# A change to a kernel

A Trainium2 kernel in raw Bass. Each change is traced through the code before it is run; then its result is given, and at the end why.

## The inputs

The reference program's inputs, by name, type and shape:

~~~text
x: float32 [3125, 256]
src: int32 [50000]
dst: int32 [50000]
L0_gnn_W1: float32 [3, 256, 256]
L0_gnn_b1: float32 [3, 256]
L0_gnn_W2: float32 [3, 256, 256]
L0_gnn_b2: float32 [3, 256]
L0_gnn_eps: float32 [3]
L0_gnn_gamma: float32 [3, 256]
L0_gnn_beta: float32 [3, 256]
L0_mix_w_qkv: float32 [256, 768]
L0_mix_b_qkv: float32 [768]
L0_mix_norm_g: float32 [256]
L0_mix_norm_b: float32 [256]
L0_mix_w_fc1: float32 [256, 768]
L0_mix_b_fc1: float32 [768]
L0_mix_w_fc2: float32 [768, 256]
L0_mix_b_fc2: float32 [256]
L0_ffn_router_w: float32 [8, 256]
L0_ffn_w1: float32 [8, 256, 256]
L0_ffn_b1: float32 [8, 256]
L0_ffn_w2: float32 [8, 256, 256]
L0_ffn_b2: float32 [8, 256]
~~~

## The kernel

This version passes the check below. Parts that the changes do not touch are left out, as marked.

~~~python
import math
import concourse.bass as bass
from concourse import mybir
from contextlib import ExitStack
def pipelined(eng, steps, count, unroll=2, head=2):
    lag = max(l for l, _ in steps)
    start = -(-(lag + head) // unroll) * unroll
    end = count // unroll * unroll
    def peeled(i):
        for l, fn in steps:
            if 0 <= i - l < count:
                fn(i - l, (i - l) % unroll, (i - l) // unroll)
# ... lines 13 to 26 left out
def graph_block_kernel(nc, x, src, dst, gW1, gb1, gW2, gb2, geps, ggamma, gbeta,
# ... lines 28 to 37 left out
    N, D = x.shape
# ... lines 39 to 41 left out
    F = w_fc1.shape[1]
    P = 125
    NT = N // P
    KD = D // 128
    KF = F // 128
# ... lines 47 to 61 left out
    GROUPS = [(sum(TOKEN_GROUPS[:g]), n) for g, n in enumerate(TOKEN_GROUPS)]
# ... lines 63 to 70 left out
    with ctx:
# ... lines 72 to 109 left out
        half = take(128, 1)
# ... lines 111 to 172 left out
        gT = take(128, 2, KF, P)
# ... lines 174 to 177 left out
        fc2 = take(128, KF, D)
        ngcol = take(128, KD)
        nbcol = take(128, KD)
        bf1 = take(128, KF)
        b1p = take(128, KF)
# ... lines 183 to 265 left out
        bank = [ctx.enter_context(nc.psum_tensor(f"bank{i}", [128, 512], fp32)) for i in range(8)]
# ... lines 267 to 275 left out
        m_mv, m_rs, m_hm, m_res, m_hT, m_hTs = sem("m_mv"), sem("m_rs"), sem("m_hm"), sem("m_res"), sem("m_hT"), sem("m_hTs")
        m_f1, m_g, m_f2, m_out = sem("m_f1"), sem("m_g"), sem("m_f2"), sem("m_out")
# ... lines 278 to 308 left out
        UNIT_AT = AT[2] + DENSE + 2
        UNITS_A_TURN = 1
# ... lines 311 to 313 left out
        def units_due(turn):
            if turn < UNIT_AT:
                return []
            first = (turn - UNIT_AT) * UNITS_A_TURN
            return list(range(first, first + UNITS_A_TURN)) if turn < TURNS - 1 else list(range(first, NUNIT + 4))
# ... lines 319 to 329 left out
        def f1_bank(t, m):
            return (4 if t % 2 == 0 or t >= AHEAD - 2 else 6) + m // 4
        def f2_bank(t):
            return 3 if t < AHEAD - 2 else 6
        def hT_bank(t):
            return 1 if t < AHEAD else 7
        def rows_of(t):
            return bass.ds(t * P, P)
        def tile_cols(t, n=1):
            return slice(t * P, (t + n) * P)
        def pairs(t, n):
            c = t.shape[1]
            return t.rearrange("p c (a w) -> p c a w", a=1).broadcast_to([128, c, n, 2])
        def in_pairs(t, c):
            n = t.shape[1] // 2
            return t.rearrange("p (a n w) -> p a n w", a=1, w=2).broadcast_to([128, c, n, 2])
        def by_pairs(t, c):
            return t.rearrange("p (c n w) -> p c n w", c=c, w=2)
        def by_tile(col, t):
            return col.rearrange("p (t a) -> p t a", a=1).broadcast_to([P, t, X])
        def by_row(row, n, parts=P):
            return row.rearrange("p (a x) -> p a x", a=1).broadcast_to([parts, n, X])
        def unit_rows(areas, q):
            at = q - unit_base[unit_group[q]]
            return areas[unit_group[q]][at * 128:(at + 1) * 128, :]
        def group_end(t):
            g = group_of[t]
            return g if t == GROUPS[g][0] + GROUPS[g][1] - 1 else None
        def own(eng, s):
            count, at = [0], {}
            def mark(i, k=None):
                count[0] += 1
                at[k] = count[0]
                i.then_inc(s, 1)
                if k is None:
                    eng.wait_ge(s, count[0])
            def after(k):
                eng.wait_ge(s, at[k])
            return mark, after
        X_FIRST = [0, 1, 3, 8, 14, 20]
# ... lines 370 to 376 stand in the diff
        LWN = L * NT
        SM, SX = 14, 32 + 5 * X
        block = ctx.enter_context(nc.Block())
        @block.sync
        def _(sp):
            sp.dma_start(eps8[:, 0:L], geps.rearrange("(a l) -> a l", a=1).broadcast_to([128, L])).then_inc(s_eps, 16)
            def load_x(first, count, nth):
                rows = x[first * P:(first + count) * P, :].rearrange("(t p) d -> p t d", p=P)
                for r in (slice(0, WIDE), slice(WIDE, P)):
                    sp.dma_start(x_all[r, first:first + count, :], rows[r, :, :]).then_inc(x_ld[nth], 16)
            for nth, first in enumerate(X_FIRST):
                load_x(first, (X_FIRST + [NT])[nth + 1] - first, nth)
            sp.dma_start(wqkv[:, :, :], w_qkv.rearrange("(k p) n -> p k n", p=128)).then_inc(s_wld, 16)
            sp.dma_start(bqkv[:, :], b_qkv.rearrange("(a n) -> a n", a=1)).then_inc(s_wld, 16)
            sp.dma_start(bqcol[:, :], b_qkv[0:D].rearrange("(k p) -> p k", p=128)).then_inc(s_wld, 16)
            for r in (slice(0, WIDE), slice(WIDE, P)):
                sp.dma_start(dst_all[r, :], dst.rearrange("(p t) -> p t", p=P)[r, :]).then_inc(w_ld, 16)
            sp.dma_start(fc1[:, :, :], w_fc1.rearrange("(k p) n -> p k n", p=128)).then_inc(f_wld, 16)
            sp.dma_start(nbcol[:, :], norm_b.rearrange("(k p) -> p k", p=128)).then_inc(f_wld, 16)
            sp.dma_start(ngcol[:, :], norm_g.rearrange("(k p) -> p k", p=128)).then_inc(f_wld, 16)
            sp.dma_start(bf1[:, :], b_fc1.rearrange("(k p) -> p k", p=128)).then_inc(f_wld, 16)
            sp.dma_start(fc2[:, :, :], w_fc2.rearrange("(k p) n -> p k n", p=128)).then_inc(f_wld, 16)
            sp.dma_start(bf2[:, :], b_fc2.rearrange("(a n) -> a n", a=1).broadcast_to([P, D])).then_inc(f_wld, 16)
            sp.wait_ge(w_pool, 1)
            sp.dma_start(dst_next[0:P - 1, :], dst[ET:E].rearrange("(p t) -> p t", t=ET)[:, 0:1]).then_inc(w_ld, 16)
            def layer_weights(l):
                done = l * NT
                if l:
                    sp.wait_ge(l_m1, done)
                sp.dma_start(W1[:, :, :], gW1[l, :, :].rearrange("(k p) n -> p k n", p=128)).then_inc(l_w, 16)
                if l:
                    sp.wait_ge(l_re, done)
                sp.dma_start(b1c[:, :], gb1[l, :].rearrange("(k p) -> p k", p=128)).then_inc(l_w, 16)
                if l:
                    sp.wait_ge(l_hb, done)
# ... lines 412 to 429 left out
            def mix_rows(area, first, n):
                return area[first * P:(first + n) * P, :].rearrange("(t p) d -> p t d", p=P)
            for c in range(5):
                sp.wait_ge(m_out, 5 * c + 5)
# ... lines 434 to 526 left out
        def _(pe):
            mm = nc.tensor.matmul
            pe.wait_ge(s_const, 5)
            def gram(t):
                pe.wait_ge(s_xn, t + 1)
                for k in range(KD):
                    i = mm(bank[2 + k][:, k * 128:D + 1], lhsT=hrow[:, t, k * 128:(k + 1) * 128], rhs=hrow[:, t, k * 128:D + 1],
# ... lines 534 to 556 left out
            for k in range(KD):
                mm(bank[4][0:1, k * 128:(k + 1) * 128], lhsT=Gs[:, k, D:D + 1], rhs=ident[:, :], start=True, stop=True)
            nc.tensor.transpose(bank[6][:, 0:128], Gs[:, 0, 128:D], ident[:, :]).then_inc(f_pe, 1)
            T_out = [(bank[2][:, 0:D], slice(0, 128)), (bank[3][:, 0:D], slice(128, D)), (bank[7][0:1, 0:D], slice(D, D + 1))]
            for m in (1, 2, 0):
# ... lines 562 to 564 left out
                for k in range(KD):
                    mm(o, lhsT=Gs[:, k, cols], rhs=wqkv[:, k, 2 * D:3 * D], start=(k == 0), stop=False)
            for m in (1, 2, 0):
                o, cols = T_out[m]
                i = mm(o, lhsT=grow[0:1, cols], rhs=bqkv[0:1, 2 * D:3 * D], start=False, stop=True)
# ... lines 570 to 572 left out
            for a in range(KD):
                for k in range(KD):
                    mm(bank[7][:, a * 128:(a + 1) * 128], lhsT=wqkv[:, k, D + a * 128:D + (a + 1) * 128],
                       rhs=Ts[:, k, a * 128:(a + 1) * 128], start=(k == 0), stop=False)
                i = mm(bank[7][:, a * 128:(a + 1) * 128], lhsT=bqkv[0:1, D + a * 128:D + (a + 1) * 128],
# ... lines 578 to 580 left out
            for m in range(KF):
                for k in range(KD):
                    i = mm(bank[6][:, m:m + 1], lhsT=fc1[:, k, m * 128:(m + 1) * 128], rhs=nbcol[:, k:k + 1],
                           start=(k == 0), stop=(k == KD - 1))
            i.then_inc(f_pe, 1)
            more_T(2)
            pe.wait_ge(f_dve, 6)
            for a in range(KD):
                i = nc.tensor.transpose(bank[5][:, a * 128:(a + 1) * 128], attn[:, a, :], ident[:, :])
            i.then_inc(f_pe, 1)
            more_T(1)
            pe.wait_ge(f_dve, 7)
            for m in range(KD):
                for a in range(KD):
                    mm(bank[2 + m][:, a * 128:(a + 1) * 128], lhsT=wqT[:, a, m * 128:(m + 1) * 128], rhs=attnT[:, a, :],
                       start=True, stop=True)
            for a in range(KD):
                i = mm(bank[4][0:1, a * 128:(a + 1) * 128], lhsT=bqcol[:, a:a + 1], rhs=attnT[:, a, :], start=True, stop=True)
            i.then_inc(f_pe, 1)
            more_T(4)
            pe.wait_ge(f_dve, 9)
            mm(bank[6][0:P, 0:D], lhsT=ones_row[0:1, 0:P], rhs=crow[0:1, :], start=True, stop=True).then_inc(f_pe, 1)
            def mix_count(t):
                if t == T_WIN:
                    pe.wait_ge(w_dve, 1)
                    mm(bank[0][0:1, 0:NT], lhsT=ones_col[:, 0:1], rhs=cnt[:, :], start=True, stop=True).then_inc(w_pe, 1)
            def mix_xf(t):
                pe.wait_ge(s_zT, t + 1)
                if t:
                    pe.wait_ge(m_pre, t)
                for k in range(KD):
                    i = mm(bank[2][0:P, 0:D], lhsT=zT[:, k, tile_cols(t)], rhs=Mw[:, k, :], start=(k == 0), stop=(k == KD - 1))
                i.then_inc(m_xf, 1)
            def mix_hT(t):
                pe.wait_ge(m_hm, t + 1)
                if t:
                    pe.wait_ge(m_hTs, t)
                else:
                    pe.wait_ge(s_zT, NT)
# ... lines 620 to 643 stand in the diff
                        fn(i - lag)
            for i in range(AHEAD):
                mix(i, (mix_f2, F2_LAG), (mix_f1, F1_LAG), (mix_hT, HT_LAG), (mix_xf, 0), (mix_count, 0))
                if i == 0:
                    more_T(4)
                if i == 1:
                    more_T(NT - next_T[0])
            def rank(j):
                pe.wait_ge(b_s4, j + 1)
                if j:
                    pe.wait_ge(b_x, j)
                mm(bank[0][:, 0:KW * NI], lhsT=tri[:, :], rhs=OH[:, j % 2, NI:], start=True, stop=False)
                for k in range(1, KW, 4):
                    i = mm(bank[0][:, k * NI:KW * NI], lhsT=ones16[:, :], rhs=S4[:, j % 2, 0:(KW - k) * NI],
                           start=False, stop=(k + 4 >= KW))
                i.then_inc(b_rank, 1)
            def permute(j):
                pe.wait_ge(b_ov, j + 1)
                pe.wait_ge(b_or, j + 1)
                if j:
                    pe.wait_ge(b_vs, j)
                else:
                    pe.wait_ge(m_hTs, AHEAD)
                for k in range(KW):
                    i = mm(bank[1][:, 0:2 * NI], lhsT=OR[:, k, :], rhs=OV[:, j % 2, k, :], start=(k == 0), stop=(k == KW - 1))
                i.then_inc(b_v, 1)
            def count(j, g):
                n = j * NG + g
                pe.wait_ge(b_g, n + 1)
                if n >= 2:
                    pe.wait_ge(b_ev, n - 1)
                elif n == 0:
                    pe.wait_ge(m_pre, NT)
                else:
                    pe.wait_ge(m_out, AHEAD - 2)
                for ii in range(min(4, NT - 4 * g)):
                    i = mm(bank[2 + n % 2][:, tile_cols(ii)], lhsT=oh[:, n % 2, ii, :], rhs=oh[:, n % 2, 4 + ii, 0:P],
                           start=True, stop=True)
                i.then_inc(b_tab, 1)
            def first_sums(t, g):
# ... lines 684 to 687 left out
                if g == 0:
                    if t == 0:
                        pe.wait_ge(s_lo, NT)
                        pe.wait_ge(m_g, NT)
# ... lines 692 to 694 left out
                for i in range(g * NT // NG, (g + 1) * NT // NG):
                    for part in range(2):
                        ins = mm(bank[4 + f][:, 0:w * P], lhsT=HsA[:, i, part, f * 128:(f + 1) * 128],
# ... lines 698 to 701 left out
            def dense(l, piece):
# ... lines 703 to 705 left out
                if a == 0:
# ... lines 707 to 710 left out
                    elif c < 2:
# ... lines 712 to 715 left out
                for i in range(QUARTERS[a], QUARTERS[a + 1]):
                    for part in range(2):
                        ins = mm(bank[b][:, 0:w * P], lhsT=hs_of(l)[:, i, part, f * 128:(f + 1) * 128],
# ... lines 719 to 722 left out
            def mlp1(l, t):
# ... lines 724 to 731 left out
                else:
                    pe.wait_ge(m_out, NT)
                for m in range(KD):
                    for k in range(KD):
                        i = mm(bank[6][:, tile_cols(m)], lhsT=W1[:, k, m * 128:(m + 1) * 128],
                               rhs=zT[:, k, tile_cols(t)], start=(k == 0), stop=(k == KD - 1))
                i.then_inc(l_m1, 1)
            def mlp2(l, t):
# ... lines 740 to 747 left out
                for k in range(KD):
                    i = mm(bank[7][0:P, 0:D], lhsT=tTs[:, n % 2, k, :], rhs=W2[:, k, :], start=(k == 0), stop=(k == KD - 1))
# ... lines 750 to 773 left out
            def tok_lg(t):
# ... lines 775 to 780 left out
                for k in range(KD):
                    i = mm(bank[5][0:P, 0:X], lhsT=tTt[:, t % 3, k, :], rhs=rwT[:, k, :], start=(k == 0), stop=(k == KD - 1))
                i.then_inc(t_lg, 1)
            def token_ranks(g):
                first, n = GROUPS[g]
# ... lines 786 to 788 left out
                m = picks[:, first * X:(first + n) * X]
                ranks, totals = bank[4][0:P, 0:n * X], bank[4][0:P, n * X:n * X + X]
                mm(ranks, lhsT=trie[0:P, 0:P], rhs=m, start=True, stop=False)
                for back in range(1, n):
                    mm(ranks[:, back * X:], lhsT=ones_e[0:P, 0:P], rhs=m[:, 0:(n - back) * X], start=False, stop=(back == n - 1))
                for i in range(n):
                    ins = mm(totals, lhsT=ones_e[0:P, 0:P], rhs=m[:, i * X:(i + 1) * X], start=(i == 0), stop=(i == n - 1))
                ins.then_inc(r_rk, 1)
            def unit_T(q):
                pe.wait_ge(u_ld[q % XS], 16 * (q // XS + 1))
                if q:
                    pe.wait_ge(u_xT, q)
                else:
                    pe.wait_ge(a_add, 2 * NC * KD)
                for k in range(KD):
                    i = nc.tensor.transpose(bank[0][:, k * 128:(k + 1) * 128], xs[:, q % XS, k * 128:(k + 1) * 128], ident[:, :])
                i.then_inc(u_T, 1)
            def unit_1(q):
                pe.wait_ge(u_xT, q + 1)
                pe.wait_ge(u_w, q + 1)
                if q >= 2:
                    pe.wait_ge(u_g, q - 1)
                for m in range(KD):
                    for k in range(KD):
                        i = mm(bank[1 + q % 2][:, m * 128:(m + 1) * 128], lhsT=wcur[:, q % 3, k * D + m * 128:k * D + (m + 1) * 128],
                               rhs=xT[:, q % 2, k, :], start=(k == 0), stop=(k == KD - 1))
                i.then_inc(u_m1, 1)
            def unit_2(q):
                pe.wait_ge(u_g, q + 1)
                if q >= 2:
                    pe.wait_ge(u_y, q - 1)
                else:
                    pe.wait_ge(l_pre, LWN)
                for k in range(KD):
                    i = mm(bank[(3, 7)[q % 2]][:, 0:D], lhsT=gTe[:, q % 2, k, :], rhs=wcur[:, q % 3, (2 + k) * D:(3 + k) * D],
                           start=(k == 0), stop=(k == KD - 1))
                i.then_inc(u_m2, 1)
            for turn in range(TURNS):
                if 0 <= turn - 2 < NT:
                    permute(turn - 2)
                for g in range(NG):
                    if 0 <= turn - 3 < NT:
# ... lines 831 to 844 stand in the diff
                    if g == 5:
                        for t in due(0, turn - 2):
                            h_T(0, t)
                pieces = pieces_due(turn)
                for l, piece in pieces[:1]:
                    dense(l, piece)
                for t in due(2, turn - 3):
                    tok_T(t)
                for l in (1, 2):
                    for t in due(l, turn - 1):
                        mlp2(l, t)
                for l, piece in pieces[1:]:
                    dense(l, piece)
                for l in range(L):
                    for t in due(l, turn):
                        mlp1(l, t)
                for t in due(1, turn - 2):
                    h_T(1, t)
                for t in due(2, turn - 4):
                    tok_lg(t)
                if turn == AT[1] + 24:
                    pe.wait_ge(g_col, 1)
                    nc.tensor.transpose(bank[4][0:1, 0:128], badcol, ident[:, :]).then_inc(g_row, 1)
                for q in units_due(turn):
                    if q < NUNIT:
                        unit_T(q)
                    if 0 <= q - 1 < NUNIT:
                        unit_1(q - 1)
                    if 0 <= q - 2 < NUNIT:
                        unit_2(q - 2)
                for t in due(2, turn - 5):
                    if group_end(t) is not None:
                        token_ranks(group_end(t))
            pe.wait_ge(g_bad, 1)
            slow = pe.value_load(bad[0:1, 0:1], min_val=0, max_val=1)
            with pe.If(slow):
                pe.sem_inc(q_go, 1)
                pe.wait_ge(q_go, 5)
                for l in range(L):
# ... lines 884 to 889 left out
                    for f in range(KD):
                        def edges(t, s, turn):
                            pe.wait_ge(q_row[s], 16 * ((l * KD + f) * (ET // 2) + turn + 1))
                            pe.wait_ge(q_oh, (l * KD + f) * ET + t + 1)
                            for c in range(NC):
                                w = min(CH, N - c * CH)
                                i = mm(bank[c][:, 0:w], lhsT=rows[:, s, f * 128:(f + 1) * 128], rhs=onehot[:, s, c * CH:c * CH + w],
# ... lines 897 to 909 left out
                    with pe.Fori(0, NT) as t:
                        pe.wait_ge(q_mlp, ((l * NT + t) * SM + 1) * 16 + 16)
                        alone(pe)
                        for m in range(KD):
                            for k in range(KD):
                                i = mm(bank[0][:, tile_cols(m)], lhsT=W1[:, k, m * 128:(m + 1) * 128],
# ... lines 916 to 918 left out
                        for k in range(KD):
                            i = mm(bank[1][0:P, 0:D], lhsT=tTs[:, 0, k, :], rhs=W2[:, k, :], start=(k == 0), stop=(k == KD - 1))
                        i.then_inc(q_mlp, 16)
                with pe.Fori(0, NT) as t:
# ... lines 923 to 927 left out
                    for k in range(KD):
                        i = mm(bank[1][0:P, 0:X], lhsT=tTs[:, 0, k, :], rhs=rwT[:, k, :], start=(k == 0), stop=(k == KD - 1))
                    i.then_inc(q_moe, 16)
                    for e in range(X):
                        w = wall[:, X - 1 - e, :]
                        pe.wait_ge(q_moe, (t * SX + 31 + 5 * e) * 16 + 16)
                        for m in range(KD):
                            for k in range(KD):
                                i = mm(bank[0][:, tile_cols(m)], lhsT=w[:, k * D + m * 128:k * D + (m + 1) * 128],
# ... lines 937 to 939 left out
                        for k in range(KD):
                            i = mm(bank[1][0:P, 0:D], lhsT=tTs[:, 1, k, :], rhs=w[:, (2 + k) * D:(3 + k) * D],
# ... lines 942 to 944 left out
        def _(dve):
# ... lines 946 to 953 left out
            def stats(t):
                dve.wait_ge(x_ld[sum(t >= first for first in X_FIRST) - 1], 32)
# ... lines 956 to 977 left out
            def count_below(n):
                for j in range(next_tile[0], min(next_tile[0] + n, NT)):
                    step(v.scalar_tensor_tensor(cmp_[:, :], dst_allf[:, :], float(j * P), ones_col[:, :], ALU.is_lt,
                                                ALU.mult, accum_out=cnt[:, j - 1:j]))
                    next_tile[0] = j + 1
# ... lines 983 to 990 left out
            count_below(2)
# ... lines 992 to 995 left out
            count_below(2)
# ... lines 997 to 1003 left out
            count_below(2)
# ... lines 1005 to 1011 left out
            v.tensor_tensor(b1p[:, :], bank[6][:, 0:KF], bf1[:, :], ALU.add)
# ... lines 1013 to 1021 left out
            def below(t):
                if t == T_WIN:
# ... lines 1024 to 1026 left out
            def starts(t):
                if t != T_WIN:
# ... lines 1029 to 1051 left out
                step(v.bn_stats(st[:, t % 4, :], mpre[:, t % 2, :]))
                v.bn_aggr(mv[:, t, :], st[:, t % 4, :]).then_inc(m_mv, 1)
            def mix_norm(t):
                dve.wait_ge(m_rs, t + 1)
                if t >= 2:
                    dve.wait_ge(m_hT, t - 1)
                v.tensor_scalar(mxn[:, t % 2, :], mpre[:, t % 2, :], mv[:, t, 0:1], rs[:, t:t + 1], ALU.subtract, ALU.mult).then_inc(m_hm, 1)
            def mix_out(t):
                dve.wait_ge(m_f2, t + 1)
                dve.wait_ge(m_res, t + 1)
                v.tensor_tensor(x_all[:, t, :], bank[f2_bank(t)][0:P, 0:D], x_all[:, t, :], ALU.add).then_inc(m_out, 1)
            flat = "p a b -> p (a b)"
            def convert():
                dve.wait_ge(w_win, 32 * NT)
                step(v.tensor_copy(wsf[:, :], wsrc[:, :]))
                step(v.tensor_copy(wdf[:, :], wdst[:, :]))
                step(v.tensor_tensor(wdf[:, :], wdf[:, :], wbase[:, :], ALU.subtract))
                step(v.tensor_scalar(wt1[:, :], wdf[:, :], 0.0, None, ALU.is_ge))
                step(v.scalar_tensor_tensor(valid[:, :], wdf[:, :], float(P), wt1[:, :], ALU.is_lt, ALU.mult))
                step(v.tensor_scalar(wt1[:, :], wsf[:, :], 1.0 / P, -(0.5 - 0.5 / P), ALU.mult, ALU.add))
                step(v.tensor_scalar(wt2[:, :], wt1[:, :], MAGIC, None, ALU.add))
                step(v.tensor_scalar(wt1[:, :], wt2[:, :], MAGIC, None, ALU.subtract))
                step(v.scalar_tensor_tensor(wt2[:, :], wt1[:, :], -float(P), wsf[:, :], ALU.mult, ALU.add))
            def tables():
                def twice(t):
                    return t.rearrange("p (n a) -> p n a", a=1).broadcast_to([128, NT * KW, 2])
                wide = "p a b w -> p (a b) w"
                step(v.tensor_scalar(s0d.rearrange(wide), twice(wt2), 1.0, None, ALU.add))
                step(v.tensor_scalar(d0d.rearrange(wide), twice(wdf), 1.0, None, ALU.add))
                step(v.scalar_tensor_tensor(wt2[:, :], wt1[:, :], 1.0, valid[:, :], ALU.add, ALU.mult))
                step(v.tensor_scalar(s1d.rearrange(wide), twice(wt2), 1.0, None, ALU.subtract))
                v.memset(ones16[:, :], 1.0)
                v.memset(rkm[:, :], 0.0).then_inc(w_dve, 1)
            def mix(i, *steps):
                for fn, lag in steps:
                    if 0 <= i - lag < NT:
# ... lines 1088 to 1098 stand in the diff
                    dve.wait_ge(b_rank, j - 1)
                    dve.wait_ge(b_ov, j - 1)
                v.tensor_tensor(by_pairs(OH[:, j % 2, NI:], KW), pairs(s1d[:, j, :, :], NI // 2), in_pairs(iotai, KW),
                                ALU.is_equal).then_inc(b_oh, 1)
            def two_columns(j):
                dve.wait_ge(b_oh, j + 1)
                if j:
                    dve.wait_ge(b_s4, j)
                mark(v.tensor_tensor(S2[:, 2 * NI:], OH[:, j % 2, NI:], OH[:, j % 2, 0:KW * NI], ALU.add), ("s2", j))
            def four_columns(j):
                after(("s2", j))
                if j >= 2:
                    dve.wait_ge(b_rank, j - 1)
                v.tensor_tensor(S4[:, j % 2, :], S2[:, 2 * NI:], S2[:, 0:KW * NI], ALU.add).then_inc(b_s4, 1)
            def own_rank(j):
                dve.wait_ge(b_rank, j + 1)
                if j:
                    dve.wait_ge(b_rk, j)
                v.tensor_tensor(OHR[:, :, :].rearrange(flat), bank[0][:, 0:KW * NI], OH[:, j % 2, NI:], ALU.mult).then_inc(b_x, 1)
            def rank_sum(j):
                dve.wait_ge(b_x, j + 1)
                if j >= 2:
                    dve.wait_ge(b_rkd, j - 1)
                    after(("rkm", j - 2))
                v.reduce_sum(rk[:, j % 2, :], OHR[:, :, :], AX.X).then_inc(b_rk, 1)
            def rank_max(j):
                dve.wait_ge(b_rk, j + 1)
                if j:
                    after(("rkm", j - 1))
                mark(v.tensor_tensor(rkm[:, :], rkm[:, :], rk[:, j % 2, :], ALU.max), ("rkm", j))
            def edge_places(j):
                if j >= 2:
                    dve.wait_ge(b_v, j - 1)
                hot = by_pairs(OH[:, j % 2, NI:], KW)
                v.tensor_tensor(OV[:, j % 2, :, 0:NI].rearrange("p k (n w) -> p k n w", w=2), hot,
                                pairs(s0d[:, j, :, :], NI // 2), ALU.mult)
# ... lines 1135 to 1246 left out
            def choose(g):
                first, n = GROUPS[g]
                dve.wait_ge(t_lgs, first + n)
                lg = logits[:, first:first + n, :]
# ... lines 1251 to 1264 left out
                v.tensor_tensor(picks[:, first * X:(first + n) * X].rearrange("p (t x) -> p t x", x=X), o1, o2, ALU.add).then_inc(r_M, 1)
                v.tensor_tensor(lead[:, first:first + n], top[1], top[0], ALU.subtract).then_inc(r_d, 1)
            def place(g):
                first, n = GROUPS[g]
# ... lines 1269 to 1282 left out
                v.reduce_sum(posf[:, 0, first:first + n], b, AX.X)
                step(v.reduce_sum(posf[:, 1, first:first + n], o2, AX.X))
                v.tensor_copy(pos[:, :, first:first + n], posf[:, :, first:first + n]).then_inc(r_pos, 1)
# ... lines 1286 to 1318 left out
            def weights(g):
                first, n = GROUPS[g]
                r = slice(first, first + n)
# ... lines 1322 to 1329 left out
                dve.wait_ge(t_acc, t + 1)
                acc = hrow[:, t, 0:D]
                step(v.scalar_tensor_tensor(acc, yg[:, t % 4, 0, :], wts[:, 0, t:t + 1], acc, ALU.mult, ALU.add))
                v.scalar_tensor_tensor(acc, yg[:, t % 4, 1, :], wts[:, 1, t:t + 1], acc, ALU.mult, ALU.add).then_inc(y_acc, 1)
            def combine_beside(q):
                first, n = GROUPS[0]
                at, room = q - unit_base[1] - 5, UNITS[1] - 5
                for i in range(n):
                    if i * room // n == at:
                        combine(first + i)
            for turn in range(TURNS):
                j, t0 = turn, turn - 3
                table_turn = 0 <= j < NT
                if table_turn:
                    if j == 0:
                        dve.wait_ge(w_pool, 3)
                        dve.wait_ge(w_dve, 3)
                    sources(j)
                if 0 <= j - 1 < NT:
                    own_rank(j - 1)
                if table_turn:
                    two_columns(j)
                if 0 <= j - 1 < NT:
                    rank_sum(j - 1)
                if table_turn:
                    four_columns(j)
                mix(turn + AHEAD, (mix_norm, 1))
                if 0 <= t0 < NT:
                    places(t0, 0)
                if 0 <= j - 7 < NT:
                    first_add(j - 7)
                if 0 <= j - 1 < NT:
                    edge_places(j - 1)
                if 0 <= t0 < NT:
                    places(t0, 1)
                if 0 <= j - 1 < NT:
# ... lines 1366 to 1378 stand in the diff
                    if 0 <= t0 < NT:
                        places(t0, g)
                mix(turn + AHEAD, (mix_pre, 0), (low, 2))
                if turn == NT + 2:
                    after(("rkm", NT - 1))
                    v.reduce_max(rkcol[:, :], rkm[:, :], AX.X).then_inc(b_max, 1)
                pieces = pieces_due(turn)
                for l, piece in pieces[:1]:
                    add_sums(l, piece)
                for l in (1, 2):
                    for t in due(l, turn - 1):
                        pre_ln(l, t)
                for l, piece in pieces[1:]:
                    add_sums(l, piece)
                for t in due(2, turn - 2):
                    x2(t)
                for l in (1, 2):
                    for t in due(l, turn - 1):
                        ln(l, t)
                for t in due(2, turn - 2):
                    tok_n(t)
                if 0 <= turn - AT[1] - 1 < 20:
                    for k in range(2 * (turn - AT[1] - 1) + 1, 2 * (turn - AT[1] - 1) + 3):
                        if k * WORDS < TABLE:
                            fold(k)
                if turn == AT[1] + 24:
                    judge()
                if turn == AT[2]:
                    token_constants()
                for t in due(2, turn - 5):
                    if group_end(t) is not None:
                        choose(group_end(t))
                for t in due(2, turn - 6):
                    if group_end(t) is not None:
                        place(group_end(t))
# ... lines 1414 to 1477 left out
                    token_step(20, lambda: v.tensor_scalar(s_a, s_b, col(1), None, ALU.is_ge))
                    token_step(21, lambda: v.tensor_tensor(s_a, s_a, rank8[:, :], ALU.mult))
                    token_step(22, lambda: v.reduce_max(col(3), s_a, AX.X))
                    token_step(23, lambda: v.tensor_scalar(s_o2, s_a, col(3), None, ALU.is_equal))
                    token_step(24, lambda: v.tensor_tensor(col(4), col(1), col(0), ALU.subtract))
                    token_step(26, lambda: v.tensor_scalar(col(6), col(5), 1.0, None, ALU.add))
                    token_step(27, lambda: v.reciprocal(col(7), col(6)))
                    token_step(28, lambda: v.tensor_tensor(col(8), col(5), col(7), ALU.mult))
                    token_step(29, lambda: v.tensor_scalar(s_o1, s_o1, col(7), None, ALU.mult))
                    token_step(30, lambda: v.scalar_tensor_tensor(s_o1, s_o2, col(8), s_o1, ALU.mult, ALU.add))
                    for e in range(X):
                        token_step(34 + 5 * e, lambda: v.tensor_tensor(stok[:, :], bank[1][0:P, 0:D], b2all[0:P, X - 1 - e, :], ALU.add))
                        token_step(35 + 5 * e, lambda: v.scalar_tensor_tensor(sacc[:, :], stok[:, :], s_o1[:, e:e + 1], sacc[:, :], ALU.mult, ALU.add))
        @block.scalar
        def _(act):
            a = nc.scalar
            mark, after = own(act, a_own)
            act.wait_ge(s_const, 5)
            def z0(t):
                act.wait_ge(s_xT, t + 1)
                a.activation(zT[:, :, tile_cols(t)], bank[t % 2][:, 0:KD * P].rearrange("p (k n) -> p k n", k=KD), ACT.Copy).then_inc(s_zT, 1)
            def high(t):
                act.wait_ge(s_xn, t + 1)
                a.activation(HsA[:, t, 0, :], hrow[:, t, 0:D], ACT.Copy).then_inc(s_hi, 1)
            for t in range(NT):
                high(t)
            for t in range(4):
                z0(t)
            act.wait_ge(f_dve, 5)
            for b in range(KD):
                for hh in range(2):
                    r = slice(hh * HD, (hh + 1) * HD)
                    i = a.activation(attn[r, b, r], bank[7][r, b * 128 + hh * HD:b * 128 + (hh + 1) * HD], ACT.Exp,
                                     bias=amax[r, b:b + 1], scale=float(HD) ** -0.5, accum_out=asum[r, b:b + 1])
            i.then_inc(f_act, 1)
# ... lines 1513 to 1533 stand in the diff
                for fn, lag in steps:
                    if 0 <= i - lag < NT:
                        fn(i - lag)
            for i in range(AHEAD):
                mix(i, (mix_hTs, HT_LAG), (mix_gelu, F1_LAG))
            def ranks_twice(j):
                act.wait_ge(b_rk, j + 1)
                if j >= 2:
                    act.wait_ge(b_or, j - 1)
                a.activation(rkd[:, j % 2, :, :], rk[:, j % 2, :].rearrange("p (k w) -> p k w", w=1).broadcast_to([128, KW, 2]),
                             ACT.Copy).then_inc(b_rkd, 1)
            def places_twice(j):
                act.wait_ge(b_v, j + 1)
                if j >= 2:
                    act.wait_ge(b_g, (j - 1) * NG)
                for end in range(2):
                    i = a.activation(Vd[:, j % 2, :, :].rearrange("p (g e c) w -> p g e (c w)", g=NG, e=2)[:, :, end, :].rearrange(
                                         "p g (c w) -> p g c w", w=2),
                                     bank[1][:, end * NI:(end + 1) * NI].rearrange("p (g c w) -> p g c w", c=4, w=1).broadcast_to(
                                         [128, NG, 4, 2]), ACT.Copy)
                i.then_inc(b_vs, 1)
            def evict(j, g):
                n = j * NG + g
                w = min(4, NT - 4 * g)
                if j == EARLY and g == 0:
                    act.wait_ge(m_out, NT)
                act.wait_ge(b_tab, n + 1)
                a.activation(table[:, j, 4 * g:4 * g + w, :].rearrange("p i d -> p (i d)"),
                             bank[2 + n % 2][0:P, 0:w * P], ACT.Copy, scale=0.125, saturate=False).then_inc(b_ev, 1)
            def relu1(l, t):
                n = l * NT + t
                act.wait_ge(l_m1, n + 1)
                act.wait_ge(l_w, WL * (l + 1))
                if n >= 2:
                    act.wait_ge(l_m2, n - 1)
# ... lines 1569 to 1579 left out
                if n == 0:
                    act.wait_ge(m_st, 16 * 5)
                if l < 2:
                    a.activation(hs_of(l + 1)[:, t, 0, :], pre[:, n % 2, :], ACT.Relu).then_inc(l_hi, 1)
            def z_next(l, t):
                n = l * NT + t
                act.wait_ge(l_hT, n + 1)
                a.activation(zT[:, :, tile_cols(t)], bank[7 if l == 0 else 5][:, 0:KD * P].rearrange("p (k n) -> p k n", k=KD), ACT.Copy).then_inc(l_zT, 1)
            def tok_Ts(t):
                act.wait_ge(t_T, t + 1)
                if t >= 3:
                    act.wait_ge(t_lg, t - 2)
                a.activation(tTt[:, t % 3, :, :], bank[5][:, 0:KD * P].rearrange("p (k n) -> p k n", k=KD), ACT.Copy).then_inc(t_Ts, 1)
            def tok_lgs(t):
                act.wait_ge(t_lg, t + 1)
                if t == 0:
                    act.wait_ge(r_const, 1)
                a.activation(logits[:, t, :], bank[5][0:P, 0:X], ACT.Copy).then_inc(t_lgs, 1)
            def unit_xT(q):
                act.wait_ge(u_T, q + 1)
                if q >= 2:
                    act.wait_ge(u_m1, q - 1)
                a.activation(xT[:, q % 2, :, :].rearrange("p k n -> p (k n)"), bank[0][:, 0:KD * 128], ACT.Copy).then_inc(u_xT, 1)
            def unit_g(q):
                act.wait_ge(u_m1, q + 1)
                if q >= 2:
                    act.wait_ge(u_m2, q - 1)
                for m in range(KD):
                    i = a.activation(gTe[:, q % 2, m, :], bank[1 + q % 2][:, m * 128:(m + 1) * 128], ACT.Gelu,
                                     bias=wcur[:, q % 3, 4 * D + m:4 * D + m + 1])
                i.then_inc(u_g, 1)
            for turn in range(TURNS):
                if 0 <= turn - 2 < NT:
                    places_twice(turn - 2)
                for g in range(NG):
                    if 0 <= turn - 3 < NT:
# ... lines 1616 to 1625 stand in the diff
                for t in due(0, turn - 1):
                    relu2(0, t)
                for t in due(0, turn - 2):
                    z_next(0, t)
                for t in due(2, turn - 3):
                    tok_Ts(t)
                for l in range(L):
                    for t in due(l, turn):
                        relu1(l, t)
                for t in due(1, turn - 2):
                    z_next(1, t)
                for t in due(2, turn - 4):
                    tok_lgs(t)
                for l in (1, 2):
                    for t in due(l, turn - 1):
                        relu2(l, t)
                for q in units_due(turn):
                    if q < NUNIT:
                        unit_xT(q)
                    if 0 <= q - 1 < NUNIT:
                        unit_g(q - 1)
            act.wait_ge(g_bad, 1)
            slow = act.value_load(bad[0:1, 0:1], min_val=0, max_val=1)
            with act.If(slow):
                act.sem_inc(q_go, 1)
                act.wait_ge(q_go, 5)
                for l in range(L):
                    act.wait_ge(q_w, WL * (l + 1))
                    with act.Fori(0, NT) as t:
                        act.wait_ge(q_mlp, ((l * NT + t) * SM + 2) * 16 + 16)
                        for m in range(KD):
                            i = a.activation(tTs[:, 0, m, :], bank[0][:, tile_cols(m)], ACT.Relu, bias=b1c[:, m:m + 1], scale=8.0)
                        i.then_inc(q_mlp, 16)
                        act.wait_ge(q_mlp, ((l * NT + t) * SM + 12) * 16 + 16)
                        a.activation(hin[:, :], spre[:, :], ACT.Relu).then_inc(q_mlp, 16)
# ... lines 1661 to 1670 left out
        def _(pool):
            g = nc.gpsimd
            mark, after = own(pool, p_own)
            g.memset(half[:, :], -0.5).then_inc(s_const, 1)
# ... lines 1675 to 1680 left out
            def rsqrt(r, e, m):
                mark(g.tensor_scalar(e, m, EPS, None, ALU.add))
                return g.tensor_tensor(r, e, half[0:P, :], ALU.pow)
# ... lines 1684 to 1737 left out
            def ln_rs(l, t):
                n = l * NT + t
                pool.wait_ge(l_mv, n + 1)
                g.tensor_tensor(rs[:, t:t + 1], ve[:, t:t + 1], half[0:P, :], ALU.pow).then_inc(l_rs, 1)
# ... lines 1742 to 1754 left out
            def tok_rs(t):
                pool.wait_ge(t_mv, t + 1)
                s = t % 2
                g.tensor_tensor(rs2[:, s:s + 1], ve2[:, s:s + 1], half[0:P, :], ALU.pow).then_inc(t_rs, 1)
# ... lines 1759 to 1767 left out
            def second_weight(n):
                first, tiles = GROUPS[n]
                pool.wait_ge(r_d, n + 1)
                g.tensor_tensor(expd[:, first:first + tiles], euler[:, 0:tiles], lead[:, first:first + tiles], ALU.pow).then_inc(r_p, 1)
# ... lines 1772 to 1835 left out
            with pool.If(slow):
# ... lines 1837 to 1843 left out
                for l in range(L):
# ... lines 1845 to 1858 left out
                    with pool.Fori(0, NT) as t:
# ... lines 1860 to 1862 left out
                        g.tensor_tensor(rs[:, 0:1], ve[:, 0:1], half[0:P, :], ALU.pow).then_inc(q_mlp, 16)
                with pool.Fori(0, NT) as t:
# ... lines 1865 to 1867 left out
                    g.tensor_tensor(rs[:, 0:1], ve[:, 0:1], half[0:P, :], ALU.pow).then_inc(q_moe, 16)
# ... lines 1869 to 1896 left out
~~~

## The check

Each version is built for the chip and then run in the instruction-level simulator with its race detector on. The run must end, and the outputs must be finite and agree with the reference within bounds. A version can fail by a data race, a semaphore race, a deadlock, NaN or inf, wrong values, a read of memory that it has not written, or a refusal by the build. The simulator fills memory that was never written with NaN and refuses most reads of bytes that still belong to an earlier tile.

## Change 1, to the kernel above

~~~diff
--- before.py
+++ after.py
@@ -370,7 +370,7 @@
         HT_LAG, F1_LAG, F2_LAG = 2, 3, 5
         MIX_TURNS = NT + F2_LAG
         AHEAD = 22
-        T_WIN = 13
+        T_WIN = 9
         WL = 6 * 16
         WIDE = 120
         NFILL = sum(-(-a.shape[0] // N) for a in xs_drams)
@@ -620,24 +620,33 @@
                 for k in range(KD):
                     i = nc.tensor.transpose(bank[hT_bank(t)][:, tile_cols(k)], mxn[:, t % 2, k * 128:(k + 1) * 128], ident[0:P, 0:P])
                 i.then_inc(m_hT, 1)
-            def mix_f1(t):
-                pe.wait_ge(m_hTs, t + 1)
-                if t > AHEAD - 2:
-                    pe.wait_ge(m_g, t)
-                elif t >= 2:
-                    pe.wait_ge(m_g, t - 1)
-                for m in range(KF):
+            def half_f1(t, half):
+                if half == 0:
+                    pe.wait_ge(m_hTs, t + 1)
+                    if t > AHEAD - 2:
+                        pe.wait_ge(m_g, t)
+                    elif t >= 2:
+                        pe.wait_ge(m_g, t - 1)
+                for m in ((0, 1, 2, 3) if half == 0 else range(4, KF)):
                     o = bank[f1_bank(t, m)][:, tile_cols(m % 4)]
                     for k in range(KD):
                         i = mm(o, lhsT=fc1[:, k, m * 128:(m + 1) * 128], rhs=hmT[:, t % 2, k, :], start=(k == 0), stop=(k == KD - 1))
                 i.then_inc(m_f1, 1)
+            def mix_f1(t):
+                half_f1(t, 0)
+                half_f1(t, 1)
+            def half_f2(t, half):
+                if half == 0:
+                    pe.wait_ge(m_g, t + 1)
+                    if t:
+                        pe.wait_ge(m_out, t)
+                for k in range(half * KF // 2, (half + 1) * KF // 2):
+                    i = mm(bank[f2_bank(t)][0:P, 0:D], lhsT=gT[:, t % 2, k, :], rhs=fc2[:, k, :], start=(k == 0), stop=(k == KF - 1))
+                if half:
+                    i.then_inc(m_f2, 1)
             def mix_f2(t):
-                pe.wait_ge(m_g, t + 1)
-                if t:
-                    pe.wait_ge(m_out, t)
-                for k in range(KF):
-                    i = mm(bank[f2_bank(t)][0:P, 0:D], lhsT=gT[:, t % 2, k, :], rhs=fc2[:, k, :], start=(k == 0), stop=(k == KF - 1))
-                i.then_inc(m_f2, 1)
+                half_f2(t, 0)
+                half_f2(t, 1)
             def mix(i, *steps):
                 for fn, lag in steps:
                     if 0 <= i - lag < NT:
@@ -831,14 +840,16 @@
                         count(turn - 3, g)
                     if 0 <= turn - 6 < NT:
                         first_sums(turn - 6, g)
-                    if g == 0 and turn < NT:
+                    if g < 2:
+                        mix(turn + AHEAD, (lambda t: half_f2(t, g), F2_LAG))
+                    if g == (1 if turn + AHEAD < MIX_TURNS else 0) and turn < NT:
                         rank(turn)
-                    if g == 0:
-                        mix(turn + AHEAD, (mix_f2, F2_LAG))
-                    if g == 2:
-                        mix(turn + AHEAD, (mix_f1, F1_LAG))
+                    if 2 <= g < 4:
+                        mix(turn + AHEAD, (lambda t: half_f1(t, g - 2), F1_LAG))
                     if g == 4:
-                        mix(turn + AHEAD, (mix_hT, HT_LAG), (mix_xf, 0))
+                        mix(turn + AHEAD, (mix_hT, HT_LAG))
+                    if g == 5:
+                        mix(turn + AHEAD, (mix_xf, 0))
                     if g == 2:
                         for t in due(0, turn - 1):
                             mlp2(0, t)
@@ -1088,11 +1099,11 @@
                         fn(i - lag)
             for i in range(AHEAD):
                 mix(i, (mix_out, F2_LAG), (mix_norm, 1), (mix_pre, 0), (starts, 1), (below, 0), (low, 2))
-                if i >= 4:
-                    count_below(2)
-                if i == AHEAD - 3:
+                if i >= 3:
+                    count_below(3)
+                if i == AHEAD - 4:
                     convert()
-                if i == AHEAD - 1:
+                if i == AHEAD - 2:
                     tables()
             def sources(j):
                 if j >= 2:
@@ -1366,13 +1377,13 @@
                     rank_max(j - 1)
                 if 0 <= t0 < NT:
                     places(t0, 2)
+                mix(turn + AHEAD, (mix_out, F2_LAG))
                 if 0 <= j - 1 < NT:
                     ranks(j - 1)
                 if 0 <= t0 < NT:
                     places(t0, 3)
                 if 0 <= t0 < NT:
                     places(t0, 4)
-                mix(turn + AHEAD, (mix_out, F2_LAG))
                 for t in due(0, turn - 1):
                     pre_ln(0, t)
                 for g in range(5, NG):
@@ -1513,21 +1524,20 @@
             def mix_hTs(t):
                 act.wait_ge(m_hT, t + 1)
                 if t >= 2:
-                    act.wait_ge(m_f1, t - 1)
+                    act.wait_ge(m_f1, 2 * (t - 1))
                 a.activation(hmT[:, t % 2, :, :], bank[hT_bank(t)][:, 0:KD * P].rearrange("p (k n) -> p k n", k=KD), ACT.Copy).then_inc(m_hTs, 1)
-            def half_gelu(t, first):
-                if first == 0:
-                    act.wait_ge(m_f1, t + 1)
-                    if t >= 2:
-                        act.wait_ge(m_f2, t - 1)
-                for m in range(first, first + KF // 2):
+            def half_gelu(t, half):
+                act.wait_ge(m_f1, 2 * t + half + 1)
+                if half == 0 and t >= 2:
+                    act.wait_ge(m_f2, t - 1)
+                for m in ((0, 1, 2, 3) if half == 0 else range(4, KF)):
                     i = a.activation(gT[:, t % 2, m, :], bank[f1_bank(t, m)][:, tile_cols(m % 4)], ACT.Gelu,
                                      bias=b1p[:, m:m + 1])
-                if first:
+                if half:
                     i.then_inc(m_g, 1)
             def mix_gelu(t):
                 half_gelu(t, 0)
-                half_gelu(t, KF // 2)
+                half_gelu(t, 1)
             for t in range(4, NT):
                 z0(t)
             def mix(i, *steps):
@@ -1616,10 +1626,10 @@
                         evict(turn - 3, g)
                     if g == 0 and 0 <= turn - 1 < NT:
                         ranks_twice(turn - 1)
-                    if g == 2:
-                        mix(turn + AHEAD, (lambda t: half_gelu(t, 0), F1_LAG))
+                    if 2 <= g < 4:
+                        mix(turn + AHEAD, (lambda t: half_gelu(t, g - 2), F1_LAG))
                     if g == 4:
-                        mix(turn + AHEAD, (mix_hTs, HT_LAG), (lambda t: half_gelu(t, KF // 2), F1_LAG))
+                        mix(turn + AHEAD, (mix_hTs, HT_LAG))
                     if g == 5:
                         for t in due(0, turn - 1):
                             normed(t)
~~~

### Trace

1. The hunks in order.
   - `T_WIN` goes from 13 to 9. It touches bank 0 (`mix_count`), `w_dve`, `w_pe`, and the start of the edge windows.
   - PE: `mix_f1` and `mix_f2` are split into halves. They touch banks from `f1_bank` and `f2_bank`, `m_f1` (now two increments a tile), `m_f2`, `hmT`, `gT`.
   - PE turn loop: f2 halves at g=0 and 1, f1 halves at g=2 and 3, `mix_hT` at 4, `mix_xf` at 5, `rank` at g=1 while the mix lasts.
   - DVE prologue: `count_below(3)` from i=3, `convert` at 18, `tables` at 20.
   - DVE turn: `mix_out` moves up to after `places(t0, 2)`.
   - ACT: `mix_hTs` waits `2 * (t - 1)`; gelu halves wait separately and run at g=2 and 3.

2. `T_WIN` and the counts. Does `cnt` still fill before `below(9)`? Three `count_below(2)` calls give 6 tiles before the prologue. In the old code i=4..12 gives 9 × 2 = 18; in the new code i=3..8 gives 6 × 3 = 18. Both total 24 before `below` runs, since `mix(...)` precedes `count_below` inside an iteration. The same columns are ready, so the count agrees exactly.

3. Bank 0 at tile 9. `mix_count` writes `bank[0][0:1, 0:NT]`, where earlier transposes were read by `z0`. All z0 tiles must be out by then: `mix_hT(0)` executes `pe.wait_ge(s_zT, NT)` at i=2, before i=9. PE's in-order queue puts the write after that. For progress, DVE reaches `below(9)` after `mix_pre(9)`, which needs `mix_xf(9)`, listed before `mix_count` on PE. `starts` has lag 1. No cycle appears.

4. `convert` at i=18 and `tables` at i=20. The gap from the window trigger grows from 13→19 to 9→18. `convert` still begins with `dve.wait_ge(w_win, 32 * NT)`, and `tables` follows it on the same engine with `step` waits. The later wait `dve.wait_ge(w_dve, 3)` at turn 0 is unaffected. The lines issuing the windows, and any overlaying of these buffers, are left out.

5. `m_f1` values. Tile t's halves raise it to 2t+1 and 2t+2. `half_gelu` waits `2 * t + half + 1`: for t=0, 1 and 2; for t=19, 39 and 40. `mix_hTs` overwrites `hmT[:, t % 2]` last read by f1(t-2), whose second half brings 2(t-1): t=2 waits 2, t=22 waits 42. All printed waits on `m_f1` are converted.

6. f1 banks. KF is 8 by the two banks of `m // 4`: half 0 writes m 0..3 in one bank and half 1 writes 4..7 in the next. Can gelu half 0 collide with f1 half 1? They sit in banks 4 and 5 (or 6 and 7), so the Trainium skill's PSUM page, which bars two engines from one bank and quadrant, is met. Reuse: t=20 reuses 4 and 5 from t=18 and waits `m_g` 19; t=21 reuses them from 20 and waits `m_g` 21. Half 1 issues after that wait on the same queue. Closed.

7. f2 halves across groups. Half 0 has k=0..3 with `start` at k=0; half 1 has k=4..7 with `stop` at 7. Between them PE issues `count(turn-3, 1)` and `first_sums(turn-6, 1)`. Turns 0, 1, 2 run t=17, 18, 19 in bank 3, while count exists only from turn 3. From turn 3 f2 uses bank 6, count uses 2 and 3, and first_sums uses 4 and 5. Hence no other `start` clears the open group. The PSUM page of the Trainium skill limits such a clear to the bank and written quadrants. `m_f2` fires on the last matmul, and PE matmuls complete in program order.

8. First counts against the mix. `count` with n=0 takes bank 2 after `m_pre` NT; n=1 takes bank 3 after `m_out` 20, covering f2(19). X_FIRST reaching 20 and first_sums' wait imply NT above 20; with NT=24, the last `mix_xf` is tile 23 at turn 1, g=5, before turn 3. `first_sums` starts at turn 6 with `m_g` NT; f1(23) is at turn 4. These remain ordered.

9. Moving `mix_xf` to g=5. Does g=5 exist? NT above 20 gives at least six groups of four. DVE consumes it in `mix_pre` after its `places` up to NG-1, so PE's count at g=5 is not held by a later DVE instruction. Fine.

10. Moving `rank` to g=1. It waits `b_s4` turn+1 and `b_x` turn, from `four_columns` and `own_rank`, both ahead of `places(t0, 0)` on DVE. Between them on PE stand count at g=0 and 1, needing places 0 and 1, and f2. DVE steps before places 1 need `b_rank` only up to j, from the previous turn. The condition `(1 if turn + AHEAD < MIX_TURNS else 0)` gives one rank per turn: turns up to 6 at g=1 for NT=24, later ones at 0.

11. `mix_out` moved up on DVE. It waits `m_f2`, raised at PE g=1. That needs places 1, already done, and for count(j,1) `b_ev` 6j, which is every eviction of the previous tile. It does not need evict(j,0), where ACT may stand in `act.wait_ge(m_out, NT)`. `permute` earlier in that turn needs `b_or` from `ranks` of the previous DVE turn, not the one now after `mix_out`. `m_res` comes from left-out lines; the tile is five steps old, and nothing printed ties it to this turn's `ranks`. No cycle is shown.

12. ACT order. At g=2 `half_gelu(t, 0)`, t=turn+19, waits `m_f2` t-1, meaning f2(turn+17), complete at PE g=1. PE half 1 at g=3 needs count(j,3), which needs evict(j,1), issued on ACT at g=1. `mix_hTs` at g=4 follows and serves f1 of the next turn. `gT[:, t % 2]` is protected by that `m_f2` wait in half 0, and half 1 follows on the same strict queue. The lambdas use g immediately, so late binding does no harm. The name `half` shadows the SBUF tensor only inside these functions, which do not use it.

13. Weighing: no printed step breaks. The riskiest new access is the split f2 accumulation with other matmuls between, closed by `f2_bank` against the banks of count and first_sums. Next is gelu half 0 beside f1 half 1, closed by separate banks and the doubled `m_f1` thresholds. What remains open is the unseen window issue, overlays and `m_res`. The forecast is that the version passes.

Verdict before the run: it passes the check (chance of passing: 80 in 100).

### Result

The version passed the check.

## Why change 1 passed

A near version failed with a data race:

~~~text
PsumBankConflict: PSUM bank conflict (core 0): Activation READ(bank6) and the earlier PE WRITE(bank6) both use PSUM bank 6, partitions 0-31, and nothing orders them: the earlier instruction is PE instruction #577 and engine Activation is only synchronized with PE instructions through #575.
Prior Instruction I-1851 :  PE Matmult out=[dt.float32@bank6_set+375:[[512, 128], [1, 125]]] in=[dt.float32@arena_set+5191:[[25932, 128], [1, 125]], dt.float32@arena_set+10274:[[25932, 128], [1, 128]]] start_tensor_calc=False stop_tensor_calc=True tile_size=(128, 128) tile_position=(0, 0) 
[cut]
~~~

From that version to this one:

~~~diff
--- before.py
+++ after.py
@@ -628,5 +628,5 @@
                     elif t >= 2:
                         pe.wait_ge(m_g, t - 1)
-                for m in range(half * KF // 2, (half + 1) * KF // 2):
+                for m in ((0, 1, 2, 3) if half == 0 else range(4, KF)):
                     o = bank[f1_bank(t, m)][:, tile_cols(m % 4)]
                     for k in range(KD):
@@ -1531,5 +1531,5 @@
                 if half == 0 and t >= 2:
                     act.wait_ge(m_f2, t - 1)
-                for m in range(half * KF // 2, (half + 1) * KF // 2):
+                for m in ((0, 1, 2, 3) if half == 0 else range(4, KF)):
                     i = a.activation(gT[:, t % 2, m, :], bank[f1_bank(t, m)][:, tile_cols(m % 4)], ACT.Gelu,
                                      bias=b1p[:, m:m + 1])
~~~

The easiest place to break was the first gelu half running while PE still writes the tile's second half. `half_gelu(t, 0)` now waits only `2 * t + half + 1`, which orders it after the first half of f1 alone. `f1_bank` changes bank every four slices (`m // 4`).

What keeps it right is `(0, 1, 2, 3) if half == 0 else range(4, KF)`, written on both PE and ACT. The first half fills and reads one bank; the second uses the next.

The near version cut at `KF // 2`. Its write at `bank6_set+375` is `tile_cols(3)`, likely m=3 of an odd tile. PE was known only through #575 while #577 wrote. With two matmuls per m, #575 is likely the last of m=2, so `KF // 2` is 3. Slice 3 then belonged to the second half but shared bank 6 with slices 0 to 2, which ACT was reading.

The columns are disjoint, yet the message counts a conflict per bank and partitions, and the Trainium skill's PSUM page says a different address in the same bank and quadrant still collides. The kernel before the change also split gelu at `KF // 2`, but `act.wait_ge(m_f1, t + 1)` waited for the whole tile.

On a chip. No chip run of this version is shown, and a pass in the simulator leaves that open.

The trace in hindsight. Step 6 decided it, by the right reason (separate banks and the doubled `m_f1`) but with a wrong size. "KF is 8 by the two banks" is false: with 8 the near version's ranges would equal this version's and could not have raced; its message fits `KF // 2` of 3, so KF is 6 or 7. Step 6's "writes 4..7" falls with it: the second half is `range(4, KF)`.

Step 7's "k=0..3" and "k=4..7 with `stop` at 7" are false too: the f2 halves are k=0..2 and 3..KF-1, with stop at KF-1. The bank argument there is unaffected.

NT=24 in steps 8 and 10 is false: `sp.wait_ge(m_out, 5 * c + 5)` for c up to 4 waits for 25, and `mix_out` adds one a tile, so NT is at least 25. With 25, the last `mix_xf` is tile 24 at turn 2, f1(24) is at turn 5, and `rank` stays at g=1 through turn 7; the orderings of steps 8 and 10 still hold. Step 11's "6j" is false with it: `count` takes four tiles a group, so NG is at least 7 and the wait is `b_ev` j * NG, still every eviction of the previous tile. Steps 4 and 11 left the window issue, overlays and `m_res` open; the pass settles them for the simulator only.

To carry over. When a tile's producer and consumer are split into halves with separate semaphore counts, find the real slice count and check that the cut falls on a PSUM bank boundary, since disjoint columns of one bank still conflict.
